# State-space mixing and softly gated eight-expert feed-forward over sixteen chunks

A Trainium2 kernel in raw Bass, and a series of changes to it. Each change is traced through the code, then its result is given.

The kernel carries sixteen chunks of 512 tokens through a scan-based mixing layer and a feed-forward layer of eight experts weighted by two softmaxes, with normalisation and residual adds around both. Each engine runs its own program: the tensor engine multiplies and transposes into PSUM, the scalar engine rounds operands to high parts and applies activations, the vector and Pool engines form low parts, sums and statistics, and the sync engine issues the DMAs. Inside the body a chunk has 32 units, four per expert, and the mixing of the next chunk is interleaved at the unit numbers in the `..._AT` tables. Buffers rotate by two, three or four slots: `acc` by chunk parity, `x1` by `c % X1S`, and `hid` by `k % RING`. Counting semaphores with `wait_ge` order everything between engines.

## The inputs

The reference program's inputs, by name, type and shape:

~~~text
L0_attn_u: float32 [16, 512, 128]
L0_attn_a_params: float32 [32]
L0_attn_B_w: float32 [64, 128]
L0_attn_C_w: float32 [128, 64]
L0_attn_D: float32 [128]
L0_ffn_w_router: float32 [128, 8]
L0_ffn_w_gating: float32 [128, 8]
L0_ffn_w_gate: float32 [8, 128, 512]
L0_ffn_w_up: float32 [8, 128, 512]
L0_ffn_w_down: float32 [8, 512, 128]
~~~

## The kernel

This version passes the check below. Parts that the changes do not touch are left out, as marked.

~~~python
from contextlib import ExitStack
import numpy as np
import concourse.bass as bass
from concourse import mybir
P = 128
NCHUNK, SEQ, D = 16, 512, 128
NT = SEQ // P
NS = 64
E, F = 8, 512
NB = F // P
UNITS = E * NB
WCOLS = 3 * F
LAG = 3
RING = 4
GATE_SHARP = 10.0
AHEAD = 4
PIECES = WCOLS // F
TENSOR_AT = {"turn_cw": 4, "turn_x": 5, "bu": 9, "c": 15, "turn_y": 16, "turn_xe": 26,
             "logits": 27}
SCALAR_AT = {"cw_t": 3, "hi_x": 8, "du": 8, "hi_w": 13, "fin_a": 19, "fin_b": 20, "z_a": 18, "z_b": 18,
             "hi_xe": 26, "silus": 28}
VECTOR_AT = {"weights": 1, "stats_x": 1, "var_x": 2, "norm_x": 3, "lo_x": 7, "enter": 8, "scan": 9,
             "fin_turn": 6, "fin_stats": 14, "fin_var": 14, "fin_shift": 15, "leave": 12, "lo_w": 13, "y": 15, "stats_y": 16, "var_y": 16,
             "shift": 18, "stats_x1": 22, "var_x1": 22, "norm_x1": 24, "lo_xe": 26, "softmax": 27, "exps": 30,
             "products": 31}
GPSIMD_AT = {"rstd_x": 2, "fin_rstd": 15, "fin_add": 21, "rstd_y": 16, "residual": 18, "rstd_x1": 22}
LN_EPS = 1e-5
MIX_EPS = 1e-9
HALF = SEQ // 2
WARM = (13, 3, 6, 18, 3)
SPLIT_BEFORE = (8, 10)
SMALL = 32
PROJ = P + D + 2 * E
FIN_STORED = 16 * (D // SMALL)
X1S = 3
POOL_LO = (1, 3)
def on_pool(k):
    return k % 4 in POOL_LO
N_POOL_LO = sum(on_pool(k) for k in range(UNITS))
N_DVE_LO = UNITS - N_POOL_LO
def lo_count(k):
    return sum(on_pool(j) == on_pool(k) for j in range(k + 1))
def build(nc, x_in, proj_in, a_in, sines_in, d_in, wgate_in, wup_in, wdown_in, out):
    f32, f32r = mybir.dt.float32, mybir.dt.float32r
    ALU, ACT, AX = mybir.AluOpType, mybir.ActivationFunctionType, mybir.AxisListType
    x_tok = x_in.rearrange("b (j p) d -> b p j d", p=P)
    out_tok = out.rearrange("b (j p) d -> b p j d", p=P)
    wdown_v = wdown_in.rearrange("e (b p) h -> e p b h", p=P)
    out_dram = nc.dram_tensor("out_scratch", [SEQ, D], f32, kind="Internal").ap()
    cw_dram = nc.dram_tensor("cw_scratch", [2, E * NT, P], f32, kind="Internal").ap()
    with ExitStack() as ctx:
        def sb(name, shape, dt=f32):
            return ctx.enter_context(nc.sbuf_tensor(name, shape, dt))
        def ps(name):
            return ctx.enter_context(nc.psum_tensor(name, [P, SEQ], f32))
        def sem(name):
            return ctx.enter_context(nc.semaphore(name))
        ident = sb("ident", [P, P])
        half = sb("half", [P, NT])
# ... lines 60 to 70 left out
        acc = sb("acc", [P, 2, SEQ])
        act_hi, act_lo = sb("act_hi", [P, SEQ], f32r), sb("act_lo", [P, SEQ], f32r)
        x_sb, xn = sb("x_sb", [P, NT, D]), sb("xn", [P, NT, D])
        y_sb = sb("y_sb", [P, SEQ])
        v_sb, sum_sb = sb("v_sb", [P, SEQ]), sb("sum_sb", [P, SEQ])
        z_sb = sb("z_sb", [P, NT, D])
        x1 = sb("x1", [P, X1S, NT, D])
        o_sb = sb("o_sb", [P, NT, D])
        acc_t, ffn = sb("acc_t", [P, SEQ]), sb("ffn", [P, NT, D])
        trig = sb("trig", [P, SEQ])
        proj_hi, proj_lo = sb("proj_hi", [P, P + D], f32r), sb("proj_lo", [P, P + D], f32r)
        router = sb("router", [P, 2, 2 * E], f32r)
        a_col, sines = sb("a_col", [NS // 2, 1]), sb("sines", [NS // 2, P])
        d_col = sb("d_col", [P, 1])
        ang = sb("ang", [P, 8])
        low = sb("low", [P, 2, SMALL + 1])
        high = sb("high", [P, 2, 4])
        stats, mv = sb("stats", [P, NT, 6]), sb("mv", [P, NT, 2])
        var_eps, rstd, shift = sb("var_eps", [P, NT]), sb("rstd", [P, NT]), sb("shift", [P, NT])
# ... lines 90 to 114 left out
        logits_ready, raw_read, lg_ready, silus_ready = sem("logits_ready"), sem("raw_read"), sem("lg_ready"), sem("silus_ready")
        cw_ready, cw_turned, cw_t_ready = sem("cw_ready"), sem("cw_turned"), sem("cw_t_ready")
        xn_tile, z_tile, x1_tile, fin_tile = sem("xn_tile"), sem("z_tile"), sem("x1_tile"), sem("fin_tile")
        w_half, act_hi_half, warmed = sem("w_half"), sem("act_hi_half"), sem("warmed")
        g_done, u_done, gate_ready, hid_ready = sem("g_done"), sem("u_done"), sem("gate_ready"), sem("hid_ready")
        hi_ready, lo_dve, lo_pool = sem("hi_ready"), sem("lo_dve"), sem("lo_pool")
        down_done, part_ready, part_added = sem("down_done"), sem("part_ready"), sem("part_added")
        fin_link, fin_turned, fin_var, fin_rstd = sem("fin_link"), sem("fin_turned"), sem("fin_var"), sem("fin_rstd")
        fin_stored, fin_loaded = sem("fin_stored"), sem("fin_loaded")
        fin_shift, fin_z, fin_ready = sem("fin_shift"), sem("fin_z"), sem("fin_ready")
        MIX_LINKS, SOFT_LINKS, FIN_LINKS, ADDS = 11, 8, 3, E - 1
        def for_chunks(body):
            for c in range(NCHUNK):
                body(c, c % 2, c == 0, c == NCHUNK - 1)
        block = ctx.enter_context(nc.Block())
        @block.sync
        def _(sp):
            def load_x(c):
                sp.dma_start(x_sb[:], x_tok[c]).then_inc(x_loaded, 16)
            def load_expert(e):
                if e >= 2:
                    sp.wait_ge(w_lo_done, PIECES * (e - 1))
                s = e % 2
                sp.dma_start(stage[:, s, 0:F], wgate_in[e]).then_inc(w_loaded[s], 16)
                sp.dma_start(stage[:, s, F:2 * F], wup_in[e]).then_inc(w_loaded[s], 16)
                sp.dma_start(stage[:, s, 2 * F:].rearrange("p (b h) -> p b h", b=NB),
                             wdown_v[e]).then_inc(w_loaded[s], 16)
            def store_cw(c, par):
                sp.wait_ge(cw_t_ready, c + 1)
                sp.dma_start(cw_dram[par], cw_t[:]).then_inc(cw_stored, 16)
            def spread_cw(c, par, e, first):
                if e == 0:
                    sp.wait_ge(cw_stored, 16 * (c + 1))
                if not (first and e < 4):
                    sp.wait_ge(part_ready, E * c + e - 3)
                row = cw_dram[par, e * NT:(e + 1) * NT, :].rearrange("j p -> (j p)")
                row = row.rearrange("(a t) -> a t", a=1).broadcast_to([P, SEQ])
                sp.dma_start(cw_b[:, e % 4, :], row).then_inc(cw_spread[e % 4], 16)
            def turn_blocks(c):
                sp.wait_ge(fin_turned, c + 1)
                if c > 0:
                    sp.wait_ge(fin_loaded, 16 * c)
                blocks = out_dram.rearrange("(b c) (a r) -> a c b r", c=SMALL, r=SMALL)
                for a in range(D // SMALL):
                    sp.dma_start(blocks[a], acc_t[a * SMALL:(a + 1) * SMALL, :].rearrange("c (b r) -> c b r", r=SMALL)
                                 ).then_inc(fin_stored, 16)
            def load_blocks(c):
                sp.wait_ge(fin_stored, FIN_STORED * (c + 1))
                if c > 0:
                    sp.wait_ge(fin_z, c)
                sp.dma_start(ffn[:], out_dram.rearrange("(j p) d -> p j d", p=P)).then_inc(fin_loaded, 16)
            def store_out(c):
                sp.wait_ge(fin_ready, c + 1)
                sp.dma_start(out_tok[c], o_sb[:]).then_inc(out_free, 16)
            sp.dma_start(a_col[:], a_in).then_inc(angle_loaded, 16)
            sp.dma_start(sines[:], sines_in).then_inc(angle_loaded, 16)
            load_x(0)
            sp.dma_start(proj[:], proj_in).then_inc(small_loaded, 16)
            sp.dma_start(d_col[:], d_in).then_inc(small_loaded, 16)
            for e in range(AHEAD + 2):
                load_expert(e)
            def body(c, par, first, last):
                if not last:
                    sp.wait_ge(x1_ready, c + 1)
                    load_x(c + 1)
                store_cw(c, par)
                for e in range(E):
                    spread_cw(c, par, e, first)
                    if e == 3 and not first:
                        turn_blocks(c - 1)
                        load_blocks(c - 1)
                    if e == E - 1 and not first:
                        store_out(c - 1)
                    if first and e + AHEAD + 2 < E:
                        load_expert(e + AHEAD + 2)
            for_chunks(body)
            store_out(NCHUNK - 1)
            sp.wait_ge(out_free, 16 * (NCHUNK + 1))
            sp.wait_ge(cw_stored, 16 * NCHUNK)
        @block.tensor
        def _(pe):
            def exact(dst, w_h, w_l, x_h, x_l, start=True, stop=True):
                nc.tensor.matmul(dst, w_h, x_h, start=start, stop=False)
                nc.tensor.matmul(dst, w_h, x_l, start=False, stop=False)
                return nc.tensor.matmul(dst, w_l, x_h, start=False, stop=stop)
            def turn(dst, src):
                for j in range(NT):
                    last = nc.tensor.transpose(dst[:, j * P:(j + 1) * P], src(j), ident[:])
                return last
            def turn_tiles(n):
                for j in range(NT):
                    if j < NT - 1:
                        pe.wait_ge(xn_tile, (NT - 1) * n + j + 1)
                    else:
                        pe.wait_ge(xn_ready, n + 1)
                    last = nc.tensor.transpose(n_ps[:, j * P:(j + 1) * P], xn[:, j, :], ident[:])
                return last
            def keep_warm(n):
                for i in range(n):
                    last = nc.tensor.matmul(y_ps[1][:, 0:2 * P].rearrange("p (a b) -> p a b", a=2), ident[:],
                                            ident[:].unsqueeze(1).broadcast_to([P, 2, P]), start=True, stop=True)
                return last
            def keep_warm_split():
                w = proj_hi[:, 0:P]
                for i in range(8):
                    nc.tensor.matmul(y_ps[1][:, 0:SEQ - P], w, act_hi[:, 0:SEQ - P], start=True, stop=True)
                for i in range(8):
                    nc.tensor.matmul(y_ps[1][:].rearrange("p (a t) -> p a t", a=2), w,
                                     act_hi[:, 0:HALF].unsqueeze(1).broadcast_to([P, 2, HALF]), start=True, stop=True)
                for i in range(8):
                    nc.tensor.matmul(y_ps[1][:].rearrange("p (t a) -> p t a", a=2), w,
                                     act_hi[:, 0:HALF].unsqueeze(2).broadcast_to([P, HALF, 2]), start=True, stop=True)
            def mix_turn_x(c):
                pe.wait_ge(xn_ready, 2 * c + 1)
                pe.wait_ge(cw_t_ready, c)
                turn(n_ps, lambda j: xn[:, j, :]).then_inc(xn_turned, 1)
            def mix_bu(c, prologue=False):
                if prologue:
                    pe.wait_ge(trig_link, 1)
                else:
                    pe.wait_ge(raw_read, c)
                pe.wait_ge(act_hi_ready, 2 * c + 1)
                pe.wait_ge(act_lo_ready, 2 * c + 1)
                exact(m_ps[:], proj_hi[:, 0:P], proj_lo[:, 0:P], act_hi[:], act_lo[:]).then_inc(bu_ready, 1)
            def mix_c(c):
                pe.wait_ge(act_hi_ready, 2 * c + 2)
                pe.wait_ge(act_lo_ready, 2 * c + 2)
                exact(m_ps[:], proj_hi[:, P:P + D], proj_lo[:, P:P + D], act_hi[:], act_lo[:]).then_inc(mixed_ready, 1)
            def mix_turn_y(c, first):
                pe.wait_ge(y_ready, c + 1)
                turn(n_ps, lambda j: y_sb[:, j * P:(j + 1) * P]).then_inc(y_turned, 1)
            def mix_turn_xe(c):
                pe.wait_ge(xn_ready, 2 * c + 2)
                turn(n_ps, lambda j: xn[:, j, :]).then_inc(xe_turned, 1)
            def mix_logits(c, par):
                pe.wait_ge(xe_hi_ready, c + 1)
                pe.wait_ge(xe_lo_ready, c + 1)
                for j in range(NT):
                    t, at = slice(j * P, (j + 1) * P), 4 * E * j
                    nc.tensor.matmul(m_ps[:, at:at + 4 * E], xe_hi[:, par, t], router[:], start=True, stop=False)
                    last = nc.tensor.matmul(m_ps[:, at:at + 2 * E], xe_lo[:, par, t], router[:, 0, :], start=False, stop=True)
                last.then_inc(logits_ready, 1)
            def mix_turn_cw(c):
                pe.wait_ge(cw_ready, c + 1)
                nc.tensor.transpose(n_ps[:, 0:P], cw_pad[:], ident[:]).then_inc(cw_turned, 1)
            def turn_out_last(c, par):
                pe.wait_ge(part_added, ADDS * (c + 1))
                pe.wait_ge(cw_t_ready, c + 1)
                turn(n_ps, lambda j: acc[:, par, j * P:(j + 1) * P]).then_inc(fin_turned, 1)
            def gate_up(c, par, k, first):
                e, b, buf = k // NB, k % NB, k % 2
                if first and b == 0:
                    pe.wait_ge(w_lo_done, PIECES * (e + 1))
                for dst, off, used, done in ((g_ps[buf], 0, gate_ready, g_done), (u_ps[buf], F, hid_ready, u_done)):
                    if not (first and k < 2):
                        pe.wait_ge(used, UNITS * c + k - 1)
                    cols = slice(off + b * P, off + (b + 1) * P)
                    exact(dst[:], w_hi[:, e, cols], w_lo[:, e, cols], xe_hi[:, par, :],
                          xe_lo[:, par, :]).then_inc(done, 1)
            def down(c, k, first, last_unit=False):
                e, b = k // NB, k % NB
                pe.wait_ge(hi_ready, UNITS * c + k + 1)
                if last_unit:
                    pe.wait_ge(lo_dve, N_DVE_LO * NCHUNK + on_pool(k))
                elif on_pool(k):
                    pe.wait_ge(lo_pool, N_POOL_LO * c + lo_count(k))
# ... lines 281 to 287 left out
                last = exact(y_ps[e % 2][:], w_hi[:, e, cols], w_lo[:, e, cols],
                             hid_hi[:, k % RING, :], hid_lo[:, k % RING, :], start=b == 0, stop=b == NB - 1)
                last.then_inc(down_done, 1)
            pe.wait_ge(angle_loaded, 32)
            nc.tensor.matmul(m_ps[:, 0:1], sines[:], a_col[:], start=True, stop=True).then_inc(omega_ready, 1)
            pe.wait_ge(const_ready, 4)
            keep_warm(WARM[0])
            turn_tiles(0).then_inc(xn_turned, 1)
            keep_warm(WARM[1])
            pe.wait_ge(act_hi_ready, 1)
            keep_warm_split()
            pe.wait_ge(proj_split, 2)
            mix_bu(0, prologue=True)
            keep_warm(WARM[2])
            mix_c(0)
            mix_turn_y(0, True)
            keep_warm(WARM[3])
            turn_tiles(1).then_inc(xe_turned, 1)
            keep_warm(WARM[4]).then_inc(warmed, 1)
            pe.wait_ge(xe_hi_ready, 1)
            pe.wait_ge(xe_lo_ready, 1)
            def body(c, par, first, last):
                for k in range(UNITS):
                    gate_up(c, par, k, first)
                    if k >= LAG:
                        down(c, k - LAG, first)
                    elif not first:
                        down(c - 1, k - LAG + UNITS, False)
                    if first and k == 0:
                        mix_logits(0, 0)
                    if k == (4 if first else TENSOR_AT["turn_cw"]):
                        mix_turn_cw(c)
                    if not last:
                        if k == TENSOR_AT["turn_x"]:
                            mix_turn_x(c + 1)
                        if k == TENSOR_AT["bu"]:
                            mix_bu(c + 1)
                        if k == TENSOR_AT["c"]:
                            mix_c(c + 1)
                        if k == TENSOR_AT["turn_y"]:
                            mix_turn_y(c + 1, first)
                        if k == TENSOR_AT["turn_xe"]:
                            mix_turn_xe(c + 1)
                        if k == TENSOR_AT["logits"]:
# ... lines 332 to 335 left out
            turn_out_last(NCHUNK - 1, (NCHUNK - 1) % 2)
        @block.scalar
        def _(act):
            def round_piece(e, i):
                if i == 0:
                    act.wait_ge(w_loaded[e % 2], 48 * (e // 2 + 1))
                cols = slice(i * F, (i + 1) * F)
                nc.scalar.activation(w_hi[:, e, cols], stage[:, e % 2, cols], ACT.Copy).then_inc(w_hi_done, 1)
            def mix_hi_x(c):
                act.wait_ge(xn_turned, c + 1)
                nc.scalar.activation(act_hi[:], n_ps[:], ACT.Copy).then_inc(act_hi_ready, 1)
            def mix_du(c):
                nc.scalar.activation(y_sb[:], n_ps[:], ACT.Copy, scale=d_col[:]).then_inc(du_ready, 1)
            def mix_hi_w(c):
                act.wait_ge(w_ready, c + 1)
                nc.scalar.activation(act_hi[:], v_sb[:], ACT.Copy).then_inc(act_hi_ready, 1)
            def mix_z(c, tiles):
                if tiles[0] == 0:
                    act.wait_ge(shift_ready, c + 1)
                for j in tiles:
                    last = nc.scalar.activation(z_sb[:, j, :], n_ps[:, j * P:(j + 1) * P], ACT.Identity,
                                                bias=shift[:, j:j + 1], scale=rstd[:, j:j + 1])
                if tiles[-1] == NT - 1:
                    last.then_inc(z_ready, 1)
            def mix_hi_xe(c, par):
                act.wait_ge(xe_turned, c + 1)
                nc.scalar.activation(xe_hi[:, par, :], n_ps[:], ACT.Copy).then_inc(xe_hi_ready, 1)
            def mix_silus(c):
                act.wait_ge(lg_ready, c + 1)
                nc.scalar.activation(e_neg[:], lg[:], ACT.Silu, bias=-1.0)
                nc.scalar.activation(e_pos[:], lg[:], ACT.Silu, bias=1.0, scale=-1.0).then_inc(silus_ready, 1)
            def mix_cw_t(c, first):
                act.wait_ge(cw_turned, c + 1)
                if not first:
                    act.wait_ge(cw_stored, 16 * c)
                nc.scalar.activation(cw_t[:], n_ps[0:E * NT, 0:P], ACT.Copy).then_inc(cw_t_ready, 1)
            def fin_scale(c, tiles):
                if tiles[0] == 0:
                    act.wait_ge(fin_shift, c + 1)
                    act.wait_ge(out_free, 16 * (c + 1))
                for j in tiles:
                    last = nc.scalar.activation(o_sb[:, j, :], ffn[:, j, :], ACT.Identity,
                                                bias=shift2[:, j:j + 1], scale=rstd2[:, j:j + 1])
                if tiles[-1] == NT - 1:
                    last.then_inc(fin_z, 1)
            def silu(c, k, first):
                act.wait_ge(g_done, UNITS * c + k + 1)
                if not (first and k < 2):
                    act.wait_ge(hid_ready, UNITS * c + k - 1)
                nc.scalar.activation(gate[:, k % 2, :], g_ps[k % 2][:], ACT.Silu).then_inc(gate_ready, 1)
            def hid_high(c, k, first):
                act.wait_ge(hid_ready, UNITS * c + k + 1)
                if not (first and k < RING):
                    act.wait_ge(down_done, UNITS * c + k + 1 - RING)
                nc.scalar.activation(hid_hi[:, k % RING, :], hid[:, k % RING, :], ACT.Copy).then_inc(hi_ready, 1)
            act.wait_ge(const_ready, 4)
            nc.scalar.activation(ang[:, 6:7], ident[:, 0:1], ACT.Silu)
            act.wait_ge(small_loaded, 32)
# ... lines 394 to 447 left out
            for j in range(NT):
                nc.scalar.activation(o_sb[:, j, :], n_ps[:, j * P:(j + 1) * P], ACT.Identity, bias=shift2[:, j:j + 1],
                                     scale=rstd2[:, j:j + 1]).then_inc(fin_tile if j < NT - 1 else fin_z, 1)
        @block.vector
        def _(dve):
            def measure(src, st, link):
                for j in range(NT):
                    last = nc.vector.bn_stats(st[:, j, :], src(j))
                last.then_inc(link, 1)
            def mean_var_1(st, m, ve, link, at):
                dve.wait_ge(link, at + 1)
                nc.vector.tensor_tensor(m[:], st[:, :, 1:3], st[:, :, 4:6], ALU.add)
                nc.vector.tensor_tensor(ve[:], st[:, :, 1], st[:, :, 4], ALU.subtract).then_inc(link, 1)
            def mean_var_2(m, ve, link, at):
                dve.wait_ge(link, at + 2)
                nc.vector.tensor_tensor(m[:], m[:], pair_mean[:], ALU.mult)
                nc.vector.scalar_tensor_tensor(out=ve[:], in0=ve[:], scalar=0.25, in1=ve[:], op0=ALU.mult,
                                               op1=ALU.mult).then_inc(link, 1)
            def mean_var_3(m, ve, link, at):
                dve.wait_ge(link, at + 3)
                return nc.vector.scalar_tensor_tensor(out=ve[:], in0=m[:, :, 1], scalar=LN_EPS, in1=ve[:],
                                                      op0=ALU.add, op1=ALU.add)
            def mean_var(st, m, ve, link, at):
                mean_var_1(st, m, ve, link, at)
                mean_var_2(m, ve, link, at)
                return mean_var_3(m, ve, link, at)
            def normalise(dst, src):
                for j in range(NT):
                    last = nc.vector.tensor_scalar(dst[:, j, :], src(j), mv[:, j, 0:1], rstd[:, j:j + 1],
                                                   ALU.subtract, ALU.mult)
                return last
            def shifts(dst, m, r):
                return nc.vector.scalar_tensor_tensor(out=dst[:], in0=m[:, :, 0], scalar=-1.0, in1=r[:],
                                                      op0=ALU.mult, op1=ALU.mult)
            def mix_stats_x(c):
                dve.wait_ge(x_loaded, 16 * (c + 1))
                measure(lambda j: x_sb[:, j, :], stats, mix_link)
            def mix_var(c, n):
                at = MIX_LINKS * c + (0, 5, 8)[n - 1]
                mean_var(stats, mv, var_eps, mix_link, at).then_inc(var_ready, 1)
            def mix_norm_x(c):
                dve.wait_ge(rstd_ready, 3 * c + 1)
                normalise(xn, lambda j: x_sb[:, j, :]).then_inc(xn_ready, 1)
            def mix_lo_x(c):
                dve.wait_ge(du_ready, c + 1)
                nc.vector.tensor_tensor(act_lo[:], n_ps[:], act_hi[:].bitcast(f32), ALU.subtract).then_inc(act_lo_ready, 1)
            def mix_enter(c):
                dve.wait_ge(bu_ready, c + 1)
                nc.vector.tensor_tensor(v_sb[:], m_ps[:], trig[:], ALU.mult).then_inc(mix_link, 1)
            def mix_scan(c):
                dve.wait_ge(mix_link, MIX_LINKS * c + 4)
                nc.vector.tensor_tensor_scan(sum_sb[:], v_sb[:], v_sb[:], 0.0, ALU.add, ALU.bypass).then_inc(mix_link, 1)
            def mix_leave(c):
                dve.wait_ge(mix_link, MIX_LINKS * c + 5)
                nc.vector.tensor_tensor(v_sb[:], sum_sb[:], trig[:], ALU.mult).then_inc(w_ready, 1)
            def mix_lo_w(c):
                dve.wait_ge(w_ready, c + 1)
                dve.wait_ge(act_hi_ready, 2 * c + 2)
                nc.vector.tensor_tensor(act_lo[:], v_sb[:], act_hi[:].bitcast(f32), ALU.subtract).then_inc(act_lo_ready, 1)
            def mix_y(c):
                dve.wait_ge(mixed_ready, c + 1)
                nc.vector.tensor_tensor(y_sb[:], m_ps[:], y_sb[:], ALU.add).then_inc(y_ready, 1)
            def mix_stats_y(c):
                dve.wait_ge(y_turned, c + 1)
                measure(lambda j: n_ps[:, j * P:(j + 1) * P], stats, mix_link)
            def mix_shift(c):
                dve.wait_ge(rstd_ready, 3 * c + 2)
                shifts(shift, mv, rstd).then_inc(shift_ready, 1)
            def mix_stats_x1(c, par):
                dve.wait_ge(x1_ready, c + 1)
                measure(lambda j: x1[:, c % X1S, j, :], stats, mix_link)
            def mix_norm_x1(c, par):
                dve.wait_ge(rstd_ready, 3 * c + 3)
                normalise(xn, lambda j: x1[:, c % X1S, j, :]).then_inc(xn_ready, 1)
            def mix_lo_xe(c, par):
                dve.wait_ge(xe_hi_ready, c + 1)
                nc.vector.tensor_tensor(xe_lo[:, par, :], n_ps[:], xe_hi[:, par, :].bitcast(f32), ALU.subtract).then_inc(xe_lo_ready, 1)
            def groups(t):
                return t[:].rearrange("p j r e -> p (j r) e")
            def wide(t, n):
                return t.unsqueeze(2).broadcast_to([P, t.shape[1], n])
            def mix_softmax_in(c):
                at = SOFT_LINKS * c
                pair = "p j r -> p (j r)"
                dve.wait_ge(logits_ready, c + 1)
                nc.vector.tensor_reduce(out=lg[:].rearrange("p j r e -> p j (r e)"),
                                        in_=m_ps[:, 0:NT * 4 * E].rearrange("p (j h q) -> p j q h", j=NT, h=2),
                                        op=ALU.add, axis=AX.X).then_inc(raw_read, 1)
                dve.wait_ge(raw_read, c + 1)
                nc.vector.tensor_reduce(out=gmax[:].rearrange(pair), in_=groups(lg), op=ALU.max,
                                        axis=AX.X).then_inc(soft_link, 1)
                dve.wait_ge(soft_link, at + 1)
                nc.vector.tensor_tensor(groups(lg), groups(lg), wide(gmax[:].rearrange(pair), E),
                                        ALU.subtract).then_inc(soft_link, 1)
                dve.wait_ge(soft_link, at + 2)
                nc.vector.tensor_tensor(lg[:], lg[:], sharp[:], ALU.mult).then_inc(lg_ready, 1)
            def mix_exps(c):
                at = SOFT_LINKS * c + 2
                dve.wait_ge(silus_ready, c + 1)
                nc.vector.reciprocal(e_pos[:], e_pos[:]).then_inc(soft_link, 1)
                dve.wait_ge(soft_link, at + 1)
                nc.vector.scalar_tensor_tensor(out=groups(lg), in0=groups(e_neg), scalar=-1.0, in1=groups(e_pos),
                                               op0=ALU.mult, op1=ALU.mult).then_inc(soft_link, 1)
            def mix_products(c):
                at = SOFT_LINKS * c + 4
                dve.wait_ge(soft_link, at)
                nc.vector.tensor_tensor(pr[:], lg[:, :, 0, :], lg[:, :, 1, :], ALU.mult)
                nc.vector.tensor_reduce(out=gsum[:].rearrange("p j r -> p (j r)"), in_=groups(lg), op=ALU.add,
                                        axis=AX.X).then_inc(soft_link, 1)
                dve.wait_ge(soft_link, at + 1)
                nc.vector.tensor_reduce(out=psum_[:], in_=pr[:], op=ALU.add, axis=AX.X)
                nc.vector.tensor_tensor(den[:], gsum[:, :, 0], gsum[:, :, 1], ALU.mult).then_inc(soft_link, 1)
            def mix_weights(c):
                at = SOFT_LINKS * c + 6
                dve.wait_ge(soft_link, at)
                nc.vector.scalar_tensor_tensor(out=den[:], in0=den[:], scalar=MIX_EPS, in1=psum_[:],
                                               op0=ALU.mult, op1=ALU.add).then_inc(soft_link, 1)
                dve.wait_ge(soft_link, at + 1)
                nc.vector.reciprocal(den[:], den[:]).then_inc(soft_link, 1)
                dve.wait_ge(soft_link, at + 2)
                nc.vector.tensor_tensor(cw_pad[:, 0:E * NT].rearrange("p (e j) -> p j e", j=NT), pr[:],
                                        wide(den[:], E), ALU.mult).then_inc(cw_ready, 1)
            def fin_turn(c, par):
                dve.wait_ge(part_added, ADDS * (c + 1))
                if c > 0:
                    dve.wait_ge(fin_stored, FIN_STORED * c)
                nc.vector.transpose(acc_t[:], acc[:, par, :]).then_inc(fin_turned, 1)
            def fin_stats(c):
                dve.wait_ge(fin_loaded, 16 * (c + 1))
                measure(lambda j: ffn[:, j, :], stats2, fin_link)
            def fin_stats_last(c):
                dve.wait_ge(fin_turned, c + 1)
                measure(lambda j: n_ps[:, j * P:(j + 1) * P], stats2, fin_link)
            def fin_mean_var(c):
                mean_var(stats2, mv2, var_eps2, fin_link, FIN_LINKS * c).then_inc(fin_var, 1)
            def fin_shifts(c):
                dve.wait_ge(fin_rstd, c + 1)
                shifts(shift2, mv2, rstd2).then_inc(fin_shift, 1)
            def hidden(c, k, first):
                dve.wait_ge(gate_ready, UNITS * c + k + 1)
                dve.wait_ge(u_done, UNITS * c + k + 1)
                if not (first and k < RING):
                    cc, kk = (c, k - RING) if k >= RING else (c - 1, k - RING + UNITS)
                    if on_pool(kk):
                        dve.wait_ge(lo_pool, N_POOL_LO * cc + lo_count(kk))
                    else:
                        dve.wait_ge(lo_dve, N_DVE_LO * cc + lo_count(kk))
                nc.vector.tensor_tensor(hid[:, k % RING, :], gate[:, k % 2, :], u_ps[k % 2][:], ALU.mult).then_inc(hid_ready, 1)
            def hid_low(c, k, first, last_unit=False):
                if on_pool(k) and not last_unit:
                    return
                dve.wait_ge(hi_ready, UNITS * c + k + 1)
                nc.vector.tensor_tensor(hid_lo[:, k % RING, :], hid[:, k % RING, :], hid_hi[:, k % RING, :].bitcast(f32),
                                        ALU.subtract).then_inc(lo_dve, 1)
            def weigh(c, par, e, first):
                dve.wait_ge(down_done, UNITS * c + NB * (e + 1))
                dve.wait_ge(cw_spread[e % 4], 16 * (2 * c + e // 4 + 1))
                if e > 0 and not (first and e < 3):
                    dve.wait_ge(part_added, ADDS * c + max(e - 2, 0))
                dst = acc[:, par, :] if e == 0 else y_part[:, e % 2, :]
                nc.vector.tensor_tensor(dst, y_ps[e % 2][:], cw_b[:, e % 4, :], ALU.mult).then_inc(part_ready, 1)
            links = [0]
            def then(ins, *meanwhile):
                links[0] += 1
                ins.then_inc(trig_link, 1)
                for step in meanwhile:
                    step()
                dve.wait_ge(trig_link, links[0])
# ... lines 616 to 636 left out
            def unit(n, *meanwhile):
                co, si = low[:, 0, n:n + 1], low[:, 1, n:n + 1]
                then(nc.vector.tensor_tensor(norm, si, si, ALU.mult), *meanwhile[0:1])
                then(nc.vector.scalar_tensor_tensor(out=norm, in0=co, scalar=co, in1=norm, op0=ALU.mult,
                                                    op1=ALU.add), *meanwhile[1:2])
                then(nc.vector.tensor_scalar(norm, norm, -0.5, 1.5, ALU.mult, ALU.add), *meanwhile[2:3])
                then(nc.vector.tensor_scalar(low[:, :, n:n + 1], low[:, :, n:n + 1], norm, None, ALU.mult))
# ... lines 644 to 703 left out
            for j in range(NT + 1):
                if j < NT:
# ... lines 706 to 709 left out
                    nc.vector.tensor_tensor(x1[:, 0, j, :], x_sb[:, j, :], z_sb[:, j, :],
                                            ALU.add).then_inc(x1_tile if j < NT - 1 else x1_ready, 1)
                if j > 0:
                    if j < NT:
# ... lines 714 to 716 left out
                    last = nc.vector.bn_stats(stats[:, j - 1, :], x1[:, 0, j - 1, :])
            last.then_inc(mix_link, 1)
            mix_var(0, 3)
            dve.wait_ge(rstd_ready, 3)
            for j in range(NT):
                nc.vector.tensor_scalar(xn[:, j, :], x1[:, 0, j, :], mv[:, j, 0:1], rstd[:, j:j + 1], ALU.subtract,
                                        ALU.mult).then_inc(xn_tile if j < NT - 1 else xn_ready, 1)
            mix_lo_xe(0, 0)
            def body(c, par, first, last):
                for k in range(UNITS):
# ... lines 727 to 740 left out
                    if k in (0, 4) and not first:
                        weigh(c - 1, 1 - par, E - 2 + k // NB, False)
                    if not last:
                        if k == VECTOR_AT["stats_x"]:
                            mix_stats_x(c + 1)
                        if k == VECTOR_AT["var_x"]:
                            mix_var(c + 1, 1)
                        if k == VECTOR_AT["norm_x"]:
                            mix_norm_x(c + 1)
                        if k == VECTOR_AT["lo_x"]:
                            mix_lo_x(c + 1)
                        if k == VECTOR_AT["enter"]:
                            mix_enter(c + 1)
                        if k == VECTOR_AT["scan"]:
                            mix_scan(c + 1)
                        if k == VECTOR_AT["leave"]:
                            mix_leave(c + 1)
                        if k == VECTOR_AT["lo_w"]:
                            mix_lo_w(c + 1)
# ... lines 760 to 793 left out
            weigh(NCHUNK - 1, (NCHUNK - 1) % 2, E - 1, False)
            dve.wait_ge(part_ready, E * NCHUNK)
            dve.wait_ge(part_added, ADDS * NCHUNK - 1)
            end = (NCHUNK - 1) % 2
            nc.vector.tensor_tensor(acc[:, end, :], acc[:, end, :], y_part[:, (E - 1) % 2, :],
                                    ALU.add).then_inc(part_added, 1)
            fin_stats_last(NCHUNK - 1)
            fin_mean_var(NCHUNK - 1)
            fin_shifts(NCHUNK - 1)
            for j in range(NT):
                if j < NT - 1:
                    dve.wait_ge(fin_tile, j + 1)
                else:
                    dve.wait_ge(fin_z, NCHUNK)
                last = nc.vector.tensor_tensor(o_sb[:, j, :], x1[:, (NCHUNK - 1) % X1S, j, :], o_sb[:, j, :], ALU.add)
            last.then_inc(fin_ready, 1)
        @block.gpsimd
        def _(pool):
            def split_piece(e, i):
                pool.wait_ge(w_hi_done, PIECES * e + i + 1)
                cols = slice(i * F, (i + 1) * F)
                nc.gpsimd.tensor_tensor(w_lo[:, e, cols], stage[:, e % 2, cols], w_hi[:, e, cols].bitcast(f32),
                                        ALU.subtract).then_inc(w_lo_done, 1)
            def mix_rstd(c, n):
                pool.wait_ge(var_ready, 3 * c + n)
                nc.gpsimd.tensor_tensor(rstd[:], var_eps[:], half[:], ALU.pow).then_inc(rstd_ready, 1)
            def mix_residual(c, par):
                pool.wait_ge(z_ready, c + 1)
                nc.gpsimd.tensor_tensor(x1[:, c % X1S], x_sb[:], z_sb[:], ALU.add).then_inc(x1_ready, 1)
            def fin_rsqrt(c):
                pool.wait_ge(fin_var, c + 1)
                nc.gpsimd.tensor_tensor(rstd2[:], var_eps2[:], half[:], ALU.pow).then_inc(fin_rstd, 1)
            def fin_residual(c, par):
                pool.wait_ge(fin_z, c + 1)
                nc.gpsimd.tensor_tensor(o_sb[:], x1[:, c % X1S], o_sb[:], ALU.add).then_inc(fin_ready, 1)
            def hid_low(c, k, first):
                if not on_pool(k):
                    return
                pool.wait_ge(hi_ready, UNITS * c + k + 1)
                nc.gpsimd.tensor_tensor(hid_lo[:, k % RING, :], hid[:, k % RING, :], hid_hi[:, k % RING, :].bitcast(f32),
                                        ALU.subtract).then_inc(lo_pool, 1)
            def add_part(c, par, e):
                pool.wait_ge(part_ready, E * c + e + 1)
                if e > 1:
                    pool.wait_ge(part_added, ADDS * c + e - 1)
                nc.gpsimd.tensor_tensor(acc[:, par, :], acc[:, par, :], y_part[:, e % 2, :], ALU.add).then_inc(part_added, 1)
            nc.gpsimd.memset(ident[:], 0.0).then_inc(const_ready, 1)
            pool.wait_ge(const_ready, 2)
# ... lines 842 to 845 left out
            for j in range(NT):
                nc.gpsimd.tensor_scalar(xn[:, j, :], x_sb[:, j, :], mv[:, j, 0:1], rstd[:, j:j + 1], ALU.subtract,
                                        ALU.mult).then_inc(xn_tile if j < NT - 1 else xn_ready, 1)
            pool.wait_ge(proj_split, 1)
            nc.gpsimd.tensor_tensor(router[:, 1, :], proj[:, P + D:], router[:, 0, :].bitcast(f32), ALU.subtract)
# ... lines 851 to 888 left out
def sine_rows():
    m = np.arange(NS)
    source = np.where(m <= NS // 2, m - 1, NS - m)
    sign = np.where(m <= NS // 2, 1.0, -1.0) * (m > 0)
    wave = -np.sin(2.0 * np.pi * ((m[:, None] * m[None, :]) % NS) / NS)
    rows = np.zeros((NS // 2, NS))
    for i in range(1, NS):
        rows[source[i]] += sign[i] * wave[i]
    return np.concatenate([rows, rows], axis=1).astype(np.float32)
def kernel(L0_attn_u, L0_attn_a_params, L0_attn_B_w, L0_attn_C_w, L0_attn_D, L0_ffn_w_router, L0_ffn_w_gating,
# ... lines 899 to 914 left out
    args = [nc.dram_tensor(n, a.shape, mybir.dt.from_np(a.dtype), kind="ExternalInput").ap() for n, a in arrays.items()]
    args.append(nc.dram_tensor("x_out", (NCHUNK, SEQ, D), mybir.dt.float32, kind="ExternalOutput").ap())
# ... lines 917 to 919 left out
~~~

## The check

Each version is built for the chip and then run in the instruction-level simulator with its race detector on. The run must end, and the outputs must be finite and agree with the reference within bounds. A version can fail by a data race (a PSUM bank conflict among them), a semaphore race, a deadlock, NaN or inf, wrong values, a read of memory that it has not written, or a refusal by the build. The simulator fills memory that was never written with NaN and refuses most reads of bytes that still belong to an earlier tile.

## Change 1, to the kernel above

~~~diff
--- before.py
+++ after.py
@@ -214,16 +214,6 @@
                     last = nc.tensor.matmul(y_ps[1][:, 0:2 * P].rearrange("p (a b) -> p a b", a=2), ident[:],
                                             ident[:].unsqueeze(1).broadcast_to([P, 2, P]), start=True, stop=True)
                 return last
-            def keep_warm_split():
-                w = proj_hi[:, 0:P]
-                for i in range(8):
-                    nc.tensor.matmul(y_ps[1][:, 0:SEQ - P], w, act_hi[:, 0:SEQ - P], start=True, stop=True)
-                for i in range(8):
-                    nc.tensor.matmul(y_ps[1][:].rearrange("p (a t) -> p a t", a=2), w,
-                                     act_hi[:, 0:HALF].unsqueeze(1).broadcast_to([P, 2, HALF]), start=True, stop=True)
-                for i in range(8):
-                    nc.tensor.matmul(y_ps[1][:].rearrange("p (t a) -> p t a", a=2), w,
-                                     act_hi[:, 0:HALF].unsqueeze(2).broadcast_to([P, HALF, 2]), start=True, stop=True)
             def mix_turn_x(c):
                 pe.wait_ge(xn_ready, 2 * c + 1)
                 pe.wait_ge(cw_t_ready, c)
@@ -294,8 +284,6 @@
             keep_warm(WARM[0])
             turn_tiles(0).then_inc(xn_turned, 1)
             keep_warm(WARM[1])
-            pe.wait_ge(act_hi_ready, 1)
-            keep_warm_split()
             pe.wait_ge(proj_split, 2)
             mix_bu(0, prologue=True)
             keep_warm(WARM[2])
@@ -515,10 +503,10 @@
                 shifts(shift, mv, rstd).then_inc(shift_ready, 1)
             def mix_stats_x1(c, par):
                 dve.wait_ge(x1_ready, c + 1)
-                measure(lambda j: x1[:, c % X1S, j, :], stats, mix_link)
+                measure(lambda j: x1[:, par, j, :], stats, mix_link)
             def mix_norm_x1(c, par):
                 dve.wait_ge(rstd_ready, 3 * c + 3)
-                normalise(xn, lambda j: x1[:, c % X1S, j, :]).then_inc(xn_ready, 1)
+                normalise(xn, lambda j: x1[:, par, j, :]).then_inc(xn_ready, 1)
             def mix_lo_xe(c, par):
                 dve.wait_ge(xe_hi_ready, c + 1)
                 nc.vector.tensor_tensor(xe_lo[:, par, :], n_ps[:], xe_hi[:, par, :].bitcast(f32), ALU.subtract).then_inc(xe_lo_ready, 1)
~~~

The change removes `keep_warm_split`, its call and the tensor engine's wait on `act_hi_ready` before it, and makes `mix_stats_x1` and `mix_norm_x1` index `x1` by `par` instead of `c % X1S`. Two things are to be checked: whether `mix_bu(0, prologue=True)` still waits for every operand it reads, and whether both functions read the `x1` slot that `mix_residual` writes for the same chunk.

`mix_bu(0, prologue=True)` waits for `trig_link` 1 and, through `2 * c + 1`, for `act_hi_ready` 1 and `act_lo_ready` 1. `pe.wait_ge(proj_split, 2)` stays on the line before it. The removed wait asked for the same `act_hi_ready` 1, and no matmul of `keep_warm_split` carried an increment, so this place holds.

`mix_residual` writes `x1[:, c % X1S]` with `X1S = 3`, while `for_chunks` hands out `par` as `c % 2`, which is never 2. Chunk 2 is written to slot 2, but `par` 0 makes `measure` and `normalise` read slot 0, where chunk 0 lies. Chunk 9 is written to slot 0, but `par` 1 selects slot 1, last filled by chunk 7. The indices agree only for chunks 0, 1, 6, 7, 12 and 13.

The wait on `x1_ready` counts writes and passes, and the slot read holds finite older rows. The gate and the experts of ten chunks therefore work on another chunk's tokens, while `fin_residual`, and for chunk 15 the closing loop on the vector engine, adds the right `x1` slot. Those outputs are wrong.

Verdict: it gives wrong values.

Result: the version gave wrong values.

~~~text
output 0 (16, 512, 128): relative error 6.226e-01 (under 2e-2 is asked for); farthest at (9, 207, 28): -3.5680460929870605 for 2.967297077178955
~~~

## Change 2, to the kernel above

~~~diff
--- before.py
+++ after.py
@@ -214,16 +214,6 @@
                     last = nc.tensor.matmul(y_ps[1][:, 0:2 * P].rearrange("p (a b) -> p a b", a=2), ident[:],
                                             ident[:].unsqueeze(1).broadcast_to([P, 2, P]), start=True, stop=True)
                 return last
-            def keep_warm_split():
-                w = proj_hi[:, 0:P]
-                for i in range(8):
-                    nc.tensor.matmul(y_ps[1][:, 0:SEQ - P], w, act_hi[:, 0:SEQ - P], start=True, stop=True)
-                for i in range(8):
-                    nc.tensor.matmul(y_ps[1][:].rearrange("p (a t) -> p a t", a=2), w,
-                                     act_hi[:, 0:HALF].unsqueeze(1).broadcast_to([P, 2, HALF]), start=True, stop=True)
-                for i in range(8):
-                    nc.tensor.matmul(y_ps[1][:].rearrange("p (t a) -> p t a", a=2), w,
-                                     act_hi[:, 0:HALF].unsqueeze(2).broadcast_to([P, HALF, 2]), start=True, stop=True)
             def mix_turn_x(c):
                 pe.wait_ge(xn_ready, 2 * c + 1)
                 pe.wait_ge(cw_t_ready, c)
@@ -294,8 +284,6 @@
             keep_warm(WARM[0])
             turn_tiles(0).then_inc(xn_turned, 1)
             keep_warm(WARM[1])
-            pe.wait_ge(act_hi_ready, 1)
-            keep_warm_split()
             pe.wait_ge(proj_split, 2)
             mix_bu(0, prologue=True)
             keep_warm(WARM[2])
~~~

The change removes the function `keep_warm_split`, its one call in the tensor engine's prologue, and the wait on `act_hi_ready` in front of that call. Two things are to be checked: whether the waits left before and inside `mix_bu(0, prologue=True)` cover `act_hi`, `act_lo`, `proj_hi` and `proj_lo`, and whether nothing later relies on what the removed matmuls left in `y_ps[1]`.

`mix_bu(0, prologue=True)` reads `act_hi`, `act_lo` and the first `P` columns of `proj_hi` and `proj_lo`. It waits for `trig_link` 1, `act_hi_ready` 1 and `act_lo_ready` 1, and `pe.wait_ge(proj_split, 2)` stays directly before the call. `mix_hi_x` increments `act_hi_ready` on the activation that writes `act_hi`; `mix_lo_x` increments `act_lo_ready` on the subtraction that writes `act_lo`. The removed wait asked for the same `act_hi_ready` 1, so the conditions ahead of the first matmul are the same set. No removed matmul has a `then_inc`, so every count stays.

`y_ps[1]` is 512 fp32 columns, 2,048 bytes, one bank. Its first real group is expert 1, unit 4, where `start=b == 0` is true and `exact` writes the whole tensor. The Trainium skill's page "PSUM — Partial Sum Buffer" states that such a first matmul clears the bank's written bits and overwrites. `weigh` for expert 1 waits for `down_done` at `NB * (e + 1)` = 8, after unit 7. Nothing left by the removed matmuls is added to or read.

Verdict: it passes the check.

Result: the version passed the check.

## Change 3, on top of change 2

~~~diff
--- before.py
+++ after.py
@@ -15,11 +15,11 @@
 GATE_SHARP = 10.0
 AHEAD = 4
 PIECES = WCOLS // F
-TENSOR_AT = {"turn_cw": 4, "turn_x": 5, "bu": 9, "c": 15, "turn_y": 16, "turn_xe": 26,
+TENSOR_AT = {"turn_cw": 4, "bu": 9, "c": 15, "turn_y": 16, "turn_xe": 26,
              "logits": 27}
 SCALAR_AT = {"cw_t": 3, "hi_x": 8, "du": 8, "hi_w": 13, "fin_a": 19, "fin_b": 20, "z_a": 18, "z_b": 18,
              "hi_xe": 26, "silus": 28}
-VECTOR_AT = {"weights": 1, "stats_x": 1, "var_x": 2, "norm_x": 3, "lo_x": 7, "enter": 8, "scan": 9,
+VECTOR_AT = {"weights": 1, "stats_x": 1, "var_x": 2, "norm_x": 3, "turn_x": 4, "lo_x": 8, "enter": 8, "scan": 9,
              "fin_turn": 6, "fin_stats": 14, "fin_var": 14, "fin_shift": 15, "leave": 12, "lo_w": 13, "y": 15, "stats_y": 16, "var_y": 16,
              "shift": 18, "stats_x1": 22, "var_x1": 22, "norm_x1": 24, "lo_xe": 26, "softmax": 27, "exps": 30,
              "products": 31}
@@ -31,7 +31,7 @@
 SPLIT_BEFORE = (8, 10)
 SMALL = 32
 PROJ = P + D + 2 * E
-FIN_STORED = 16 * (D // SMALL)
+FIN_STORED = XN_STORED = 16 * (D // SMALL)
 X1S = 3
 POOL_LO = (1, 3)
 def on_pool(k):
@@ -47,6 +47,7 @@
     out_tok = out.rearrange("b (j p) d -> b p j d", p=P)
     wdown_v = wdown_in.rearrange("e (b p) h -> e p b h", p=P)
     out_dram = nc.dram_tensor("out_scratch", [SEQ, D], f32, kind="Internal").ap()
+    xn_dram = nc.dram_tensor("xn_scratch", [D, SEQ], f32, kind="Internal").ap()
     cw_dram = nc.dram_tensor("cw_scratch", [2, E * NT, P], f32, kind="Internal").ap()
     with ExitStack() as ctx:
         def sb(name, shape, dt=f32):
@@ -77,6 +78,7 @@
         x1 = sb("x1", [P, X1S, NT, D])
         o_sb = sb("o_sb", [P, NT, D])
         acc_t, ffn = sb("acc_t", [P, SEQ]), sb("ffn", [P, NT, D])
+        xn_b, xn_t = sb("xn_b", [P, SEQ]), sb("xn_t", [D, SEQ])
         trig = sb("trig", [P, SEQ])
         proj_hi, proj_lo = sb("proj_hi", [P, P + D], f32r), sb("proj_lo", [P, P + D], f32r)
         router = sb("router", [P, 2, 2 * E], f32r)
@@ -121,6 +123,7 @@
         down_done, part_ready, part_added = sem("down_done"), sem("part_ready"), sem("part_added")
         fin_link, fin_turned, fin_var, fin_rstd = sem("fin_link"), sem("fin_turned"), sem("fin_var"), sem("fin_rstd")
         fin_stored, fin_loaded = sem("fin_stored"), sem("fin_loaded")
+        xn_blocked, xn_stored, xn_loaded = sem("xn_blocked"), sem("xn_stored"), sem("xn_loaded")
         fin_shift, fin_z, fin_ready = sem("fin_shift"), sem("fin_z"), sem("fin_ready")
         MIX_LINKS, SOFT_LINKS, FIN_LINKS, ADDS = 11, 8, 3, E - 1
         def for_chunks(body):
@@ -150,6 +153,19 @@
                 row = cw_dram[par, e * NT:(e + 1) * NT, :].rearrange("j p -> (j p)")
                 row = row.rearrange("(a t) -> a t", a=1).broadcast_to([P, SEQ])
                 sp.dma_start(cw_b[:, e % 4, :], row).then_inc(cw_spread[e % 4], 16)
+            def turn_xn(c):
+                sp.wait_ge(xn_blocked, c)
+                if c > 1:
+                    sp.wait_ge(xn_loaded, 16 * (c - 1))
+                blocks = xn_dram.rearrange("(a r) (j b c) -> b r j a c", r=SMALL, j=NT, c=SMALL)
+                for b in range(P // SMALL):
+                    sp.dma_start(blocks[b], xn_b[b * SMALL:(b + 1) * SMALL, :].rearrange("r (j a c) -> r j a c", j=NT, c=SMALL)
+                                 ).then_inc(xn_stored, 16)
+            def load_xn(c):
+                sp.wait_ge(xn_stored, XN_STORED * c)
+                if c > 1:
+                    sp.wait_ge(act_lo_ready, 2 * c - 1)
+                sp.dma_start(xn_t[:], xn_dram).then_inc(xn_loaded, 16)
             def turn_blocks(c):
                 sp.wait_ge(fin_turned, c + 1)
                 if c > 0:
@@ -180,6 +196,9 @@
                 store_cw(c, par)
                 for e in range(E):
                     spread_cw(c, par, e, first)
+                    if e == (0 if first else 2) and not last:
+                        turn_xn(c + 1)
+                        load_xn(c + 1)
                     if e == 3 and not first:
                         turn_blocks(c - 1)
                         load_blocks(c - 1)
@@ -214,10 +233,6 @@
                     last = nc.tensor.matmul(y_ps[1][:, 0:2 * P].rearrange("p (a b) -> p a b", a=2), ident[:],
                                             ident[:].unsqueeze(1).broadcast_to([P, 2, P]), start=True, stop=True)
                 return last
-            def mix_turn_x(c):
-                pe.wait_ge(xn_ready, 2 * c + 1)
-                pe.wait_ge(cw_t_ready, c)
-                turn(n_ps, lambda j: xn[:, j, :]).then_inc(xn_turned, 1)
             def mix_bu(c, prologue=False):
                 if prologue:
                     pe.wait_ge(trig_link, 1)
@@ -232,6 +247,7 @@
                 exact(m_ps[:], proj_hi[:, P:P + D], proj_lo[:, P:P + D], act_hi[:], act_lo[:]).then_inc(mixed_ready, 1)
             def mix_turn_y(c, first):
                 pe.wait_ge(y_ready, c + 1)
+                pe.wait_ge(cw_t_ready, c)
                 turn(n_ps, lambda j: y_sb[:, j * P:(j + 1) * P]).then_inc(y_turned, 1)
             def mix_turn_xe(c):
                 pe.wait_ge(xn_ready, 2 * c + 2)
@@ -306,8 +322,6 @@
                     if k == (4 if first else TENSOR_AT["turn_cw"]):
                         mix_turn_cw(c)
                     if not last:
-                        if k == TENSOR_AT["turn_x"]:
-                            mix_turn_x(c + 1)
                         if k == TENSOR_AT["bu"]:
                             mix_bu(c + 1)
                         if k == TENSOR_AT["c"]:
@@ -330,10 +344,15 @@
                 cols = slice(i * F, (i + 1) * F)
                 nc.scalar.activation(w_hi[:, e, cols], stage[:, e % 2, cols], ACT.Copy).then_inc(w_hi_done, 1)
             def mix_hi_x(c):
-                act.wait_ge(xn_turned, c + 1)
-                nc.scalar.activation(act_hi[:], n_ps[:], ACT.Copy).then_inc(act_hi_ready, 1)
+                if c == 0:
+                    act.wait_ge(xn_turned, 1)
+                else:
+                    act.wait_ge(xn_loaded, 16 * c)
+                src = n_ps if c == 0 else xn_t
+                nc.scalar.activation(act_hi[:], src[:], ACT.Copy).then_inc(act_hi_ready, 1)
             def mix_du(c):
-                nc.scalar.activation(y_sb[:], n_ps[:], ACT.Copy, scale=d_col[:]).then_inc(du_ready, 1)
+                src = n_ps if c == 0 else xn_t
+                nc.scalar.activation(y_sb[:], src[:], ACT.Copy, scale=d_col[:]).then_inc(du_ready, 1)
             def mix_hi_w(c):
                 act.wait_ge(w_ready, c + 1)
                 nc.scalar.activation(act_hi[:], v_sb[:], ACT.Copy).then_inc(act_hi_ready, 1)
~~~

The change drops `mix_turn_x` and, for chunks after the first, routes the turned `xn` through `xn_b`, `xn_dram` and `xn_t`, which `mix_hi_x` and `mix_du` then read. Two things are to be checked: whether some engine fills `xn_b` and increments `xn_blocked` as `turn_xn` expects, and whether `mix_lo_x` subtracts `act_hi` from the same data that `mix_hi_x` rounded.

The diff itself introduces `xn_blocked` and `xn_b`, so every use of either is among its lines. `xn_blocked` appears in its declaration and in `sp.wait_ge(xn_blocked, c)`. `xn_b` appears in its declaration and as the DMA source in `turn_xn`. No engine writes the buffer, and the semaphore stays at 0.

In the first body the sync engine issues `spread_cw` for expert 0 and then calls `turn_xn(1)`, which needs `xn_blocked` 1. It stops there, so `load_xn(1)` is never reached and `xn_loaded` stays 0. `mix_hi_x` for chunk 1 waits for `xn_loaded` 16. `mix_du` follows it on the scalar queue, so `du_ready` stays at 1 and `mix_lo_x` waits for 2 on the vector engine. `split_piece` on Pool waits on `w_hi_done`, which the halted scalar queue would raise in `round_piece`. Nothing can release the first wait.

`mix_lo_x` is a second fault: it still subtracts `act_hi` from `n_ps`, while `mix_hi_x` rounds `xn_t`. Its wait on `du_ready` comes before that subtraction, so the deadlock is met first.

Verdict: it deadlocks.

Result: the version deadlocked.

~~~text
DeadlockException: Deadlock detected!
simulate(): machine quiescent with 18 timeline(s) still parked — deadlock:
  core 0 I-11874: parked on SemWait { wait: SyncWait { sync_type: semaphore, id: 126, ant_name: Some("du_ready"), wait_mode: sem_ge_imm, wait_value: Some(2), wait_reg: None }, receive_overhead_ns: 7 }
  core 0 I-11876: parked on DeviceAcquire { device: Engine { engine: DVE, component: WAIT_STAGE }, role: OTHER, parts: DeviceParts { mask: 65535, mode: 0 } }
  core 0 I-11879: parked on DeviceAcquire { device: Engine { engine: DVE, component: WAIT_STAGE }, role: OTHER, parts: DeviceParts { mask: 65535, mode: 0 } }
  core 0 I-16573: parked on SemWait { wait: SyncWait { sync_type: semaphore, id: 106, ant_name: Some("w_hi_done"), wait_mode: sem_ge_imm, wait_value: Some(17), wait_reg: None }, receive_overhead_ns: 35 }
[cut]
~~~

## Change 4, to the kernel above

~~~diff
--- before.py
+++ after.py
@@ -19,7 +19,7 @@
              "logits": 27}
 SCALAR_AT = {"cw_t": 3, "hi_x": 8, "du": 8, "hi_w": 13, "fin_a": 19, "fin_b": 20, "z_a": 18, "z_b": 18,
              "hi_xe": 26, "silus": 28}
-VECTOR_AT = {"weights": 1, "stats_x": 1, "var_x": 2, "norm_x": 3, "lo_x": 7, "enter": 8, "scan": 9,
+VECTOR_AT = {"weights": 1, "stats_x": 1, "var_x": 2, "norm_x": 3, "turn_x": 4, "lo_x": 8, "enter": 8, "scan": 9,
              "fin_turn": 6, "fin_stats": 14, "fin_var": 14, "fin_shift": 15, "leave": 12, "lo_w": 13, "y": 15, "stats_y": 16, "var_y": 16,
              "shift": 18, "stats_x1": 22, "var_x1": 22, "norm_x1": 24, "lo_xe": 26, "softmax": 27, "exps": 30,
              "products": 31}
@@ -31,7 +31,7 @@
 SPLIT_BEFORE = (8, 10)
 SMALL = 32
 PROJ = P + D + 2 * E
-FIN_STORED = 16 * (D // SMALL)
+FIN_STORED = XN_STORED = 16 * (D // SMALL)
 X1S = 3
 POOL_LO = (1, 3)
 def on_pool(k):
~~~

The change moves `lo_x` in `VECTOR_AT` from unit 7 to unit 8, adds a `turn_x` entry there, and defines `XN_STORED` equal to `FIN_STORED`. Two things are to be checked: whether `mix_lo_x` can signal `act_lo_ready` before the vector engine waits in `mix_enter` for `bu_ready`, and whether `n_ps` and `act_hi` still hold the turned chunk when the later `mix_lo_x` reads them.

At k = 8 the vector body tests `VECTOR_AT["lo_x"]` before `VECTOR_AT["enter"]`, so `mix_lo_x(c + 1)` is issued ahead of `mix_enter(c + 1)`. It waits only for `du_ready`, which `mix_du` raises from the `n_ps` turned at tensor unit 5. On the tensor engine `mix_bu` sits at unit 9, behind `gate_up` of unit 8, so `hidden` of unit 8, waiting on `gate_ready` and `u_done`, does not need it. `act_lo_ready` is raised, `mix_bu` runs, and `bu_ready` reaches `mix_enter`.

`act_hi` is next written by `mix_hi_w`, after `w_ready` from `mix_leave`. `mix_leave` follows `mix_scan` and `mix_enter` through `mix_link`, and `mix_enter` needs `bu_ready`, hence `act_lo_ready` from this `mix_lo_x`. `n_ps` is next written by `mix_turn_y`, after `y_ready`; `mix_y` needs `mixed_ready` from `mix_c`, later in the same chain. Both sources outlive the read.

The kernel has no `turn_x` key in `VECTOR_AT` and no `XN_STORED`, so none of its lines looks them up. `FIN_STORED` stays 16 * 4 = 64.

Verdict: it passes the check.

Result: the version passed the check.

## Change 5, to the kernel above

~~~diff
--- before.py
+++ after.py
@@ -294,8 +294,6 @@
             keep_warm(WARM[0])
             turn_tiles(0).then_inc(xn_turned, 1)
             keep_warm(WARM[1])
-            pe.wait_ge(act_hi_ready, 1)
-            keep_warm_split()
             pe.wait_ge(proj_split, 2)
             mix_bu(0, prologue=True)
             keep_warm(WARM[2])
~~~

The change removes the call of `keep_warm_split` and the `act_hi_ready` wait before it from the tensor engine's prologue, and leaves the function defined. Two things are to be checked: whether `y_ps[1]` is freshly started by its next real use without the removed matmuls, and whether `mix_bu(0, prologue=True)` is still ordered after the writes of `act_hi` and `proj_hi` by the waits that remain.

After the removed call the prologue's `keep_warm` still writes 256 columns of `y_ps[1]`, each matmul with `start=True, stop=True`. The first real group there is expert 1, where unit 4 gives `start=b == 0` true, and `exact` begins with a matmul over all 512 columns that overwrites the bank. The Trainium skill's page "TensorE: Matmul & The Clock Gate" states that matmuls start and complete in program order, so scratch writes land earlier. `weigh` for expert 1 reads after `down_done` 8, when units 4 to 7 are summed. The group starts fresh.

`mix_hi_x` waits for `xn_turned` 1, which `turn_tiles(0)` raises earlier in the tensor queue, then writes `act_hi` and raises `act_hi_ready`. `mix_bu` waits for that 1 itself, beside `act_lo_ready` 1 and `trig_link` 1, so the removed wait repeated a condition that remains. `pe.wait_ge(proj_split, 2)` still precedes the `proj_hi` and `proj_lo` reads. `keep_warm_split` contains no `then_inc`, so no semaphore falls short, and a function that is defined but not called issues nothing.

Verdict: it passes the check.

Result: the version passed the check.
